# A change to a kernel

A Trainium2 kernel in raw Bass. Each change is traced through the code before it is run; then its result is given, and at the end why.

## The inputs

From the reference program:

~~~python
kernel_name = 'mk_adaln_d1_jaxref_r2_5b31fd'
~~~

The reference program's inputs, by name, type and shape:

~~~text
L0_attn_x: float32 [4, 2048, 512]
L0_attn_Wq: float32 [512, 512]
L0_attn_bq: float32 [512]
L0_attn_Wk: float32 [512, 512]
L0_attn_bk: float32 [512]
L0_attn_Wv: float32 [512, 512]
L0_attn_bv: float32 [512]
L0_attn_Wo: float32 [512, 512]
L0_attn_bo: float32 [512]
L0_ffn_w_gate: float32 [1408, 512]
L0_ffn_w_up: float32 [1408, 512]
L0_ffn_w_down: float32 [512, 1408]
L0_c: float32 [4, 512]
L0_wmod: float32 [512, 3072]
~~~

## The kernel

This version passes the check below. Parts that the changes do not touch are left out, as marked.

~~~python
from contextlib import ExitStack
import concourse.bass as bass
from concourse import mybir
ALU = mybir.AluOpType
ACT = mybir.ActivationFunctionType
AX = mybir.AxisListType
F32 = mybir.dt.float32
F16 = mybir.dt.float16
I32 = mybir.dt.int32
U32 = mybir.dt.uint32
P = 128
B, L, D = 4, 2048, 512
H, HD = 16, 32
BH = B * H
TOP = L // 5
NQ = TOP + TOP % 2
QT = -(-NQ // P)
# ... lines 18 to 31 left out
W_UP = 16.0
F_UP = 64.0
H_UP = 16.0
O_UP = 64.0
# ... lines 36 to 41 left out
def need(eng, sem, value):
    if isinstance(value, int) and value <= 0:
        return
    eng.wait_ge(sem, value)
# ... lines 46 to 52 left out
class Memory:
# ... lines 54 to 59 left out
    def sem(self, name):
        self.used.append(self.nc.alloc_semaphore(name))
        return self.used[-1]
    def sems(self, name, n):
        return [self.sem(f"{name}{k}") for k in range(n)]
    def clear_sems(self):
        self.nc.clear_and_free_semaphores(self.used)
def queries(nc, keep, io, scratch, con, proj, h_hi, h_lo):
# ... lines 68 to 72 left out
    with ExitStack() as stack:
# ... lines 74 to 94 left out
        c_loaded, wmod_loaded, bq_loaded = keep.sem("c_loaded"), keep.sems("wmod_loaded", 2), keep.sem("bq_loaded")
        proj_loaded, proj_hi, proj_lo = keep.sems("proj_loaded", 4), keep.sem("proj_hi"), keep.sem("proj_lo")
# ... lines 97 to 99 left out
        x_loaded = keep.sems("x_loaded", 3)
# ... lines 101 to 104 left out
        h_stored = keep.sems("h_stored", 2)
        q_ready, q_done, q_stored = keep.sem("q_ready"), keep.sem("q_done"), keep.sems("q_stored", 2)
# ... lines 107 to 112 left out
        with nc.Block() as block:
# ... lines 114 to 158 left out
            def _(pool):
# ... lines 160 to 165 left out
                def inverse_deviation(n):
# ... lines 167 to 172 left out
                    pool.tensor_tensor(shift[:, :], mv[:, :, 0], rstd[:, :], ALU.mult).then_inc(var_eps, 1)
                    pool.wait_ge(var_eps, n * 3 + 3)
                    pool.tensor_scalar(shift[:, :], shift[:, :], -1.0, None, ALU.mult).then_inc(rstd_done, 1)
# ... lines 176 to 189 left out
            def _(ve):
# ... lines 191 to 201 left out
                def low_of_weights(k):
                    ve.wait_ge(proj_hi, 2 * k + 2)
                    ve.scalar_tensor_tensor(out=proj[k][1][:, :, :], in0=wt[k % 2][:, :, :], scalar=W_UP,
                                            in1=proj[k][0][:, :, :], op0=ALU.mult, op1=ALU.subtract).then_inc(proj_lo, 1)
                def take_queries(n, t):
# ... lines 207 to 210 left out
                    ve.scalar_tensor_tensor(out=q32[n % 2][:, t, :], in0=mm[t][:, :], scalar=1.0 / W_UP, in1=bq[:, :],
                                            op0=ALU.mult, op1=ALU.add).then_inc(q_done, 1)
# ... lines 213 to 250 left out
            def _(act):
                def high_of_weights(k, half):
                    act.wait_ge(proj_loaded[k], 16)
                    part = slice(half * KC // 2, (half + 1) * KC // 2)
                    act.activation(proj[k][0][:, part, :], wt[k % 2][:, part, :], ACT.Copy, scale=W_UP).then_inc(proj_hi, 1)
                def center(n):
                    act.wait_ge(rstd_done, n + 1)
                    for t in range(TB):
                        last = act.activation(xt[n % 3][:, t, :], xt[n % 3][:, t, :], ACT.Identity, bias=shift[:, t:t + 1],
                                              scale=rstd[:, t:t + 1])
                    last.then_inc(xhat_done, 1)
                def modulate(n, chunks):
# ... lines 263 to 265 left out
                    for c in chunks:
                        act.wait_ge(h_turned, n * KC + c + 1)
                        act.activation(h32[:, c, :], tp[c % 2][:, :], ACT.Identity, bias=con["modT"][:, 0, c, b:b + 1],
                                       scale=con["modT"][:, 1, c, b:b + 1]).then_inc(h_done, 1)
                        if c % 2 == 1:
# ... lines 271 to 274 left out
                            act.activation(h_hi[n % 2][:, c - 1:c + 1, :], h32[:, c - 1:c + 1, :], ACT.Copy)\
# ... lines 276 to 280 left out
                def take_norms(n):
                    act.wait_ge(nrm_turned, n + 1)
                    need(act, nrm_stored, n * 16)
                    act.activation(nrmT[:, :], nps[0:H, :], ACT.Copy).then_inc(nrmT_done, 1)
# ... lines 285 to 402 left out
def keys_values(nc, keep, io, scratch, con, proj, h_hi, h_lo, early, ahead):
# ... lines 404 to 408 left out
    W = L // 2
# ... lines 410 to 429 left out
    LOAD_IN = {{3: 2, ONE_BANK: 11, ONE_BANK + 1: 14}.get(k, HALF_OF[k - 2] + 1): k for k in range(2, UNITS)}
# ... lines 431 to 434 left out
    with ExitStack() as stack:
# ... lines 436 to 441 left out
        spare = m.sb("t_spare", [P, 3 * W], F32)
# ... lines 443 to 449 left out
        f_src = [m.sb("f_src", [P, FF], F32), spare[:, 0:FF], m.sb("t_r", [P, W], F32)]
        f_amax, f_scale, f_inv = (m.sb(f"f_{k}", [P, FF // BLK], F32) for k in ("amax", "scale", "inv"))
# ... lines 452 to 454 left out
        f_hi, f_lo = ([m.sb(f"f_{k}", [P, FC, P], F16),
                       spare[:, FF + at:FF + at + FF // 2].bitcast(F16).rearrange("p (c n) -> p c n", n=P)]
                      for k, at in (("hi", 0), ("lo", FF // 2)))
        nrm, a, e = (spare[:, k * W:(k + 1) * W] for k in range(3))
# ... lines 459 to 487 left out
        h_in = keep.sems("h_in", 2)
# ... lines 489 to 491 left out
        wmod_in, mod2_ready, mod2_step, mod2_done, mod_stored = (
            keep.sems("wmod_in", 2), keep.sem("mod2_ready"), keep.sem("mod2_step"), keep.sem("mod2_done"), keep.sem("mod_stored"))
        f_loaded, f_step, f_read, f_done = keep.sems("f_loaded", 2), keep.sem("f_step"), keep.sem("f_read"), keep.sem("f_done")
        f_turned, fhi_done, flo_done, f_stored = (keep.sem("f_turned"), keep.sem("fhi_done"), keep.sem("flo_done"),
                                                  keep.sems("f_stored", 2))
# ... lines 497 to 501 left out
        summed, taken, list_moved, list_in, list_turned = (keep.sem("l_summed"), keep.sem("l_taken"), keep.sem("l_moved"),
# ... lines 503 to 534 left out
        def unit_at(s, g):
            return UNIT_IN.get((s * GROUPS + g) // KC)
        def last_unit(s, g):
            return UNIT_IN.get((s * GROUPS + g) // KC - 1)
        def turned_unit(s, g):
            return UNIT_IN.get((s * GROUPS + g) // KC - 2)
        with nc.Block() as block:
            @block.sync
            def _(sp):
                def load_unit(i):
                    t, loaded = source_of(i), f_loaded[i % 2]
# ... lines 546 to 549 left out
                    if is_down(i):
                        sp.dma_start(t[:, :], down_rows[i - GATE_UNITS]).then_inc(loaded, 16)
                    else:
                        sp.dma_start(t[:, 0:D], gate_rows[i]).then_inc(loaded, 16)
                        sp.dma_start(t[:, D:2 * D], up_rows[i]).then_inc(loaded, 16)
# ... lines 555 to 572 left out
                def next_unit(s, g):
                    i = LOAD_IN.get((s * GROUPS + g) // KC)
# ... lines 575 to 609 left out
                def load_key_rows(tiles, sems, h):
                    for k, part in enumerate((0, 1, 0)):
                        sp.dma_start(tiles[h][k * HD:(k + 1) * HD, :], scratch["k"][part, 0, h * HD:(h + 1) * HD, :]).then_inc(sems[h], 16)
                for s in range(BLOCKS):
# ... lines 614 to 632 left out
                    if s * GROUPS < max(SUM_AT) <= (s + 1) * GROUPS:
                        sp.wait_ge(taken, PARTS)
# ... lines 635 to 653 left out
            def _(pool):
# ... lines 655 to 658 left out
                def scale_unit(i):
                    n = columns(i)
                    pool.wait_ge(f_read, i + 1)
                    pool.tensor_tensor(blocks(f_quant[:, 0:n]), blocks(f_quant[:, 0:n]), per_block(f_scale[:, 0:n // BLK], n // BLK),
                                       ALU.mult).then_inc(f_done, 1)
# ... lines 664 to 680 left out
            def _(ve):
                def quantise(i, step):
# ... lines 683 to 685 left out
                    amax, scale, inv = f_amax[:, 0:nb], f_scale[:, 0:nb], f_inv[:, 0:nb]
# ... lines 687 to 692 left out
                    elif step == 1:
                        need(ve, f_done, i)
                        ve.tensor_scalar(scale, amax, 1.0 / 6.0, 1e-12, ALU.mult, ALU.max).then_inc(f_step, 1)
                    elif step == 2:
                        ve.reciprocal(inv, scale).then_inc(f_step, 1)
                    elif step == 3:
                        ve.scalar_tensor_tensor(out=blocks(src), in0=blocks(src), scalar=TIE_DOWN,
                                                in1=per_block(inv, nb), op0=ALU.mult, op1=ALU.mult).then_inc(f_step, 1)
                    elif step == 4:
                        ve.tensor_scalar(mg.bitcast(I32), src.bitcast(I32), EXP_BITS, None, ALU.bitwise_and).then_inc(f_step, 1)
                    elif step == 5:
                        ve.tensor_scalar(mg, mg, 1.0, ROUND, ALU.max, ALU.mult).then_inc(f_step, 1)
# ... lines 705 to 709 left out
                def low_of_unit(i):
                    n = columns(i)
                    ve.wait_ge(fhi_done, i + 1)
                    ve.scalar_tensor_tensor(out=f_rows[1][:, 0:n], in0=f_quant[:, 0:n], scalar=F_UP, in1=f_rows[0][:, 0:n],
                                            op0=ALU.mult, op1=ALU.subtract).then_inc(flo_done, 1)
                def take_mod(n):
# ... lines 716 to 723 left out
                    else:
# ... lines 725 to 728 left out
                        ve.scalar_tensor_tensor(out=mag[lanes, :], in0=raw[lanes, :], scalar=-1.0, in1=raw[lanes, :],
                                                op0=ALU.mult, op1=ALU.max).then_inc(mod2_step, 1)
                        ve.wait_ge(mod2_step, at + 3)
                        ve.tensor_scalar(mag[lanes, :], mag[lanes, :], 0.25, 2.0, ALU.max, ALU.mult).then_inc(mod2_step, 1)
                        ve.wait_ge(mod2_step, at + 4)
                        ve.tensor_tensor(out, sgn[lanes, :], mag[lanes, :], ALU.mult).then_inc(mod2_done, 1)
# ... lines 735 to 742 left out
                def keep_trial(k):
                    ve.wait_ge(summed_up, k + 1)
                    ve.tensor_scalar(enough[:, :], c_ps[:, 0:1], float(TOP), None, ALU.is_ge).then_inc(pick_step, 1)
                    ve.wait_ge(pick_step, k + 1)
                    ve.copy_predicated(best[:, :], enough[:, :], trial[:, :]).then_inc(settled, 1)
                def rank(g):
                    lim = best[:, :].bitcast(F32)
                    if g == 0:
# ... lines 751 to 755 left out
                        ve.tensor_tensor_scan(r[:, :], ones[:, :], e[:, :], 0.0, ALU.mult, ALU.add).then_inc(counted, 1)
                    elif g == 3:
                        ve.wait_ge(offset_ready, 1)
                        ve.tensor_scalar(left[:, :], c_ps[:, 1:2], -1.0, float(TOP), ALU.mult, ALU.add).then_inc(pick_step, 1)
# ... lines 760 to 762 left out
                        ve.scalar_tensor_tensor(out=e[:, :], in0=r[:, :], scalar=left[:, :], in1=e[:, :], op0=ALU.is_le,
                                                op1=ALU.mult).then_inc(pick_step, 1)
# ... lines 765 to 767 left out
                        ve.tensor_tensor_scan(r[:, :], ones[:, :], a[:, :], 0.0, ALU.mult, ALU.add).then_inc(counted, 1)
                    elif g == 6:
                        ve.wait_ge(offset_ready, 2)
                        ve.scalar_tensor_tensor(out=r[:, :], in0=r[:, :], scalar=c_ps[:, 3:4], in1=a[:, :], op0=ALU.add,
                                                op1=ALU.mult).then_inc(pick_step, 1)
# ... lines 773 to 791 left out
                def mark_high(p):
# ... lines 793 to 797 left out
                    ve.tensor_tensor(row_at[p % 2][:, :, :, :], row_at[p % 2][:, :, :, :],
                                     row[:, :, :].unsqueeze(2).to_broadcast([P, TILES, HIGH, QH]), ALU.mult).then_inc(marked, 1)
# ... lines 800 to 809 left out
                def rows_of_tokens():
                    ve.wait_ge(list_turned, 1)
                    turned = c_ps[:, 0:QT * BH].rearrange("p (t h) -> p t h", h=BH)
                    ve.scalar_tensor_tensor(out=con["chosen"][:, 0:QT - 1, :], in0=turned[:, 0:QT - 1, :], scalar=float(H),
                                            in1=base[:, :].unsqueeze(1).to_broadcast([P, QT - 1, BH]), op0=ALU.mult, op1=ALU.add).then_inc(early["listed"], 1)
                    ve.scalar_tensor_tensor(out=con["chosen"][0:LOW, QT - 1, :], in0=turned[0:LOW, QT - 1, :], scalar=float(H),
                                            in1=base[0:LOW, :], op0=ALU.mult, op1=ALU.add).then_inc(early["listed"], 1)
                def top_of_chunk(j):
# ... lines 818 to 820 left out
                    else:
                        ve.tensor_reduce(early["top_last"][:, :], c_ps[:, :], AX.X, ALU.max, negate=True).then_inc(warm_max, 1)
                        ve.wait_ge(warm_max, j + 1)
                        ve.tensor_scalar(early["by_group"][:, :], early["group"][:, :], early["top_last"][:, 0:1], None, ALU.mult)\
# ... lines 825 to 834 left out
                def first_head(w):
                    if w in (-6, -4):
                        u = (w + 6) // 2
                        ve.wait_ge(taken, PARTS)
# ... lines 839 to 846 left out
                ve.memset(v32[:, :, :, HD:VCOLS], 1.0 / O_UP).then_inc(ones_set, 1)
# ... lines 848 to 866 left out
                for s in range(BLOCKS):
                    for g in range(GROUPS):
# ... lines 869 to 872 left out
                        for unit, step in STEPS_AT.get(at, ()):
# ... lines 874 to 891 left out
            def _(act):
                def high_of_unit(i):
# ... lines 894 to 896 left out
                    act.activation(f_rows[0][:, 0:n], f_quant[:, 0:n], ACT.Copy, scale=F_UP).then_inc(fhi_done, 1)
                def take_sums(p):
                    act.wait_ge(summed, p + 1)
                    act.activation(blocks_of[:, p, :, :], g_ps[p % 2][0:HIGH * QH, 0:LOW * QH].rearrange("p (l h) -> p h l", h=QH),
                                   ACT.Copy).then_inc(taken, 1)
                def first_head(w):
                    if w in (0, 16):
                        u = w // 16
                        act.wait_ge(early["q_turned"], u + 1)
                        act.activation(early["q_max"][u][:, :], c_ps[0:KROWS, 0:NQ], ACT.Copy).then_inc(warm_taken, 1)
                    elif w == 15:
                        act.wait_ge(warm_rows, 1)
                        act.wait_ge(warm_copied, 1)
                        act.activation(early["q_exp"][0][KROWS:KROWS + 2, :], c_ps[0:2, 0:NQ], ACT.Copy).then_inc(warm_taken, 1)
                def take_values(s, t):
# ... lines 912 to 914 left out
                    act.activation(v32[:, :, t, 0:HD], heads_of(mm[t][:, :]), ACT.Copy, scale=1.0 / W_UP).then_inc(v_done, 1)
                act.wait_ge(bias_loaded, 32)
                for s in range(BLOCKS):
                    for g in range(GROUPS):
                        at = s * GROUPS + g
                        if g < KC:
# ... lines 921 to 923 left out
                            act.activation(k32[:, g, :], mm[g][:, :], ACT.Identity, bias=bk[:, g:g + 1],
                                           scale=1.0 / W_UP).then_inc(k_done, 1)
                        if g == KC:
                            act.wait_ge(k_done, s * KC + KC)
                            need(act, k_stored, s * 32)
                            act.activation(k_hi[:, :, :], k32[:, :, :], ACT.Copy).then_inc(khi_done, 1)
# ... lines 930 to 940 left out
            def _(pe):
# ... lines 942 to 988 left out
                def list_sums(p):
# ... lines 990 to 992 left out
                    need(pe, taken, p - 1)
# ... lines 994 to 1062 left out
def attend(nc, keep, scratch, con, ffn, early, ahead, shared, banks, then):
# ... lines 1064 to 1078 left out
    PROJECT_AT = {5: (-2, 0, False), 7: (-2, 1, True), 1: (-3, 2, True), 3: (-3, 3, False)}
    CHUNKS_AT = {0: ((1, 3), (1, 4)), 2: ((1, 5), (1, 6)), 4: ((2, 0),), 6: ((2, 1), (2, 2))}
    with ExitStack() as stack:
# ... lines 1082 to 1088 left out
        at_o = PB * PER * NQ
        o32 = shared[0:OROWS, at_o:at_o + QT * P]
        bo = early["bo"]
        o_odd = m.sb("o_odd", [P, QT, VCOLS], F32)
        o_both = m.sb("o_both", [P, QT, VCOLS], F32)
        o_inv = m.sb("o_inv", [P, QT], F32)
        o_div = m.sb("o_div", [P, QT, HD], F32)
        o_split = m.sb("o_split", [P, QT, KROWS], F16)
        oT = [m.sb(f"oT{u}", [KROWS, NQ], F16) for u in range(2)]
        wo_head = [m.sb(f"wo_head{u}", [KROWS, D], F16) for u in range(2)]
        token = m.sb("token", [P, QT, BH], U32)
        bv_head = [m.sb(f"bv_head{u}", [P, HD], F32) for u in range(2)]
        o_tile = [[part[:, 2 * t:2 * t + 2, :].rearrange("p c d -> p (c d)").bitcast(F32) for t in range(QT)]
                  for part in ffn["dn"]]
        ps_max, ps_exp, ps_out, ps_misc = banks[0:2], *banks[2:5]
# ... lines 1104 to 1110 stand in the diff
                                                   keep.sem("top_done"))
        rows_ready, rows_done = keep.sem("rows_ready"), keep.sem("rows_done")
        group_step, top_gathered = keep.sem("group_step"), keep.sem("top_gathered")
        s_ready, p_done, pv_done = keep.sem("s_ready"), keep.sem("p_done"), keep.sem("pv_done")
        qexp_done = keep.sem("qexp_done")
        o_done, o_turned, o_step, o_divided = (keep.sem("o_done"), keep.sem("o_turned"), keep.sem("o_step"),
                                               keep.sem("o_divided"))
        o_stored = keep.sems("o_stored", QT)
        o_zeroed = con["o_zeroed"]
        ahead.clear_sems()
        wo = then["wo"]
        o_rows = scratch["o"].rearrange("b l d -> (b l) d")
        o_blocks = scratch["o"].rearrange("b (j t p) d -> b j p t d", t=TB, p=P)
        v_d = scratch["v"].rearrange("b h p t r -> (b h) p t r")
        k_d = [scratch["k"][part].rearrange("b (h r) l -> (b h) r l", r=HD) for part in range(2)]
        def rows_of(t, total=NQ):
            return min(P, total - t * P)
# ... lines 1128 to 1137 left out
        def has(i, d):
            return not isinstance(i, int) or 0 <= i + d < BH
        with nc.Block() as block:
            @block.sync
            def _(sp):
                f_front, f_run = then["sync"](sp, o_divided, o_stored)
                def load_wo(h):
                    need(sp, o_proj, (h - 1) * QT)
# ... lines 1146 to 1165 left out
                def slot(i, u):
# ... lines 1167 to 1176 left out
                    if i == FRONT_IN:
                        for t in range(QT):
                            sp.wait_ge(o_stored[t], 16 * H)
                        f_front()
                    load_bv(i)
                    if i >= 1:
                        load_wo(i - 1)
                sp.wait_ge(token_set, 3)
                for i in range(BH):
                    slot(i, i % 2)
                load_wo(BH - 1)
                f_run()
            def in_turn(i, u, d):
                h = i + d
                if isinstance(i, int):
                    return (h // 2 + 1) * 16
                return (h + (2 - (u + d) % 2)) * 8
            @block.gpsimd
            def _(pool):
# ... lines 1196 to 1202 stand in the diff
                            if h % H == 0:
                                pool.wait_ge(o_zeroed, 16 * (L // N) * (h // H + 1))
                        pool.indirect_dma_start(o_rows, bass.IndirectOffsetOnAxis(ap=token[0:n, t, h:h + 1], axis=0),
                                                o_tile[h % 2][t][0:n, :], None, compute_op=ALU.add).then_inc(o_stored[t], 16)
                pool.wait_ge(token_set, 3)
                for h in range(BH):
                    if h >= 3:
                        cut_queries(pool, early, h)
                    if 1 <= h < BH - 2:
                        fetch_queries(pool, scratch, con, early, h + 2)
                    if h >= 6:
                        scatter(h - 6)
                f_constants, f_residual, f_modulate, f_scale_h, f_run = then["gpsimd"](pool)
                f_constants()
                scatter(BH - 6)
# ... lines 1218 to 1232 left out
            def _(ve):
                ve.memset(ps_out[:, :], 0.0).then_inc(o_pad, 1)
# ... lines 1235 to 1238 left out
                ve.tensor_scalar(early["bv"][:, :], early["bv"][:, :], O_UP, None, ALU.mult).then_inc(token_set, 1)
                f_hidden, f_moments, f_normalise, f_quantise, f_low_of_x, f_run = then["vector"](ve)
                def max_chunk(h, u, c):
                    t, half = c // 2, c % 2
                    ve.wait_ge(max_ready, h * CH + c + 1)
                    ps = ps_max[(u + c) % 2]
# ... lines 1245 to 1247 left out
                    else:
                        ve.tensor_reduce(top_last[:, :], ps[:, 0, :], AX.X, ALU.max, negate=True).then_inc(max_done, 1)
                        ve.wait_ge(max_done, h * CH + CH)
                        need(ve, top_gathered, h)
                        ve.tensor_scalar(by_group[:, :], group[:, :], top_last[:, 0:1], None, ALU.mult).then_inc(group_step, 1)
                def top_rows(h):
                    ve.tensor_reduce(top1[:, 0:QT - 1], top[:, :, :], AX.X, ALU.min).then_inc(top_step, 1)
                    ve.wait_ge(top_gathered, h + 1)
                    ve.tensor_reduce(top1[0:Q_LAST, QT - 1:QT], ps_misc[0:Q_LAST, 0:4], AX.X, ALU.min).then_inc(top_step, 1)
                    ve.wait_ge(top_step, h * 3 + 2)
                    need(ve, rows_ready, h)
                    ve.tensor_copy(top_parts[:, :, 0], top1[:, :]).then_inc(top_step, 1)
                    ve.wait_ge(top_step, h * 3 + 3)
                    ve.tensor_tensor(top_parts[:, :, 1], top1[:, :], top_parts[:, :, 0], ALU.subtract).then_inc(top_done, 1)
                def queries_again(h, u):
# ... lines 1263 to 1268 stand in the diff
                    ve.tensor_copy(oT[u][:, :], bank[0:KROWS, 0:NQ]).then_inc(o_back_taken, 1)
                def divide(h, u, bank, loaded):
                    ve.wait_ge(o_turned, h + 1)
                    turned = bank[:, 0:QT * OROWS].rearrange("p (t r) -> p t r", r=OROWS)
                    ve.tensor_copy(o_odd[:, :, :], turned[:, :, VTILE:OROWS]).then_inc(o_step, 1)
                    ve.wait_ge(o_step, h * 5 + 1)
                    ve.tensor_tensor(o_both[:, :, :], turned[:, :, 0:VCOLS], o_odd[:, :, :], ALU.add).then_inc(o_step, 1)
                    ve.wait_ge(o_step, h * 5 + 2)
                    ve.reciprocal(o_inv[:, :], o_both[:, :, HD]).then_inc(o_step, 1)
                    ve.wait_ge(o_step, h * 5 + 3)
                    need(ve, o_cut, h)
                    ve.tensor_tensor(o_div[:, :, :], o_both[:, :, 0:HD],
                                     o_inv[:, :].unsqueeze(2).to_broadcast([P, QT, HD]), ALU.mult).then_inc(o_divided, 1)
                    ve.wait_ge(o_divided, h + 1)
                    ve.wait_ge(bv_in[u], loaded)
# ... lines 1284 to 1294 left out
                    ve.sem_inc(top_step, 3)
                    ve.sem_inc(top_done, 1)
                    ve.sem_inc(qexp_done, 1)
                    for c in range(EARLY):
                        max_chunk(1, 1, c)
                def slot(i, u):
                    for k in range(STEPS):
                        if k == GATHER_AT and has(i, 1):
                            top_rows(i + 1)
                        for d, c in CHUNKS_AT.get(k, ()):
                            if has(i, d):
                                max_chunk(i + d, (u + d) % 2, c)
                        if k == TURN_AT and has(i, -1):
                            divide(i - 1, 1 - u, ps_misc, in_turn(i, u, -1))
                        if k == OUT_AT and has(i, 1):
# ... lines 1310 to 1315 stand in the diff
                        f_quantise(0)
                        f_moments(1, 1)
# ... lines 1318 to 1328 stand in the diff
            def _(act):
                scale = HD ** -0.5
                f_high_of_x, f_gate, f_run = then["scalar"](act)
                def take_queries(h, u):
                    act.wait_ge(q_turned, h + 1)
                    need(act, max_ready, h * CH - CH)
                    need(act, qexp_done, h - 1)
                    act.activation(q_max[u][:, :], ps_misc[0:KROWS, 0:NQ], ACT.Copy).then_inc(qsel_done, 1)
                def take_top(h, u):
                    act.wait_ge(rows_ready, h + 1)
                    need(act, s_ready, h * STEPS - STEPS)
                    act.activation(q_exp[u][KROWS:KROWS + 2, :], ps_misc[0:2, 0:NQ], ACT.Copy).then_inc(rows_done, 1)
                def exponentials(i, k):
                    act.wait_ge(s_ready, i * STEPS + k + 1)
                    need(act, pv_done, i * STEPS + k - PB + 1)
                    act.activation(p32[k % PB][:, :, :], ps_exp[:, :, 0:NQ], ACT.Exp, bias=con["p_bias"][:, 0:1],
                                   scale=scale).then_inc(p_done, 1)
                def take_output(h):
                    act.wait_ge(pv_done, h * STEPS + STEPS)
                    need(act, o_turned, h)
                    act.activation(o32[:, 0:NQ], ps_out[0:OROWS, 0:NQ], ACT.Copy).then_inc(o_done, 1)
                def take_rows(h, u, t, bank):
# ... lines 1351 to 1357 stand in the diff
                    act.wait_ge(o_pad, 2)
                def slot(i, u):
                    for k in range(STEPS):
                        exponentials(i, k)
                        if k == QUERIES_AT and has(i, 2):
                            take_queries(i + 2, u)
                        if k == OUT_AT and has(i, -1):
                            take_output(i - 1)
                        if k == ROWS_AT and has(i, 1):
# ... lines 1367 to 1386 stand in the diff
            def _(pe):
                f_turn_x, f_gate_up, f_run = then["tensor"](pe, o_taken)
                def turn_queries(h, u):
                    pe.wait_ge(q_cut, h + 1)
                    if isinstance(h, int) and h < 2:
                        need(pe, qsel_done, h)
# ... lines 1393 to 1399 stand in the diff
                                         start=True, stop=True)
                    last.then_inc(q_turned, 1)
                def scores_for_max(h, u, c, loaded):
                    t, half = c // 2, c % 2
                    if c == 0:
                        pe.wait_ge(km_in[u], loaded * 3)
# ... lines 1406 to 1412 stand in the diff
                            at = half * HALF + s * 512
                            last = pe.matmul(ps[:, s, :], q_max[u][:, t * P:(t + 1) * P], k_max[u][:, at:at + 512],
                                             start=True, stop=True)
                    else:
                        for j in range(4):
                            last = pe.matmul(ps[j * HD:j * HD + Q_LAST, 0, :], q_max[u][:, t * P:NQ],
                                             k_max[u][:, j * QUARTER:(j + 1) * QUARTER], start=True, stop=True)
                    last.then_inc(max_ready, 1)
                def gather_last(h):
                    pe.wait_ge(group_step, h + 1)
                    if isinstance(h, int):
                        pe.wait_ge(qsel_done, min(h + 2, BH))
                        if h == BH - 1:
                            pe.wait_ge(rows_done, h)
                    else:
# ... lines 1428 to 1430 left out
                    pe.matmul(ps_misc[0:HD, 0:4], same_row[:, :], by_group[:, :], start=True, stop=True).then_inc(top_gathered, 1)
                def rows(h):
# ... lines 1433 to 1435 left out
                    for t in range(QT):
                        n = rows_of(t)
                        last = pe.matmul(ps_misc[0:2, t * P:t * P + n], top_parts[0:n, t, :], con["ident16"][0:n, 0:n],
                                         start=True, stop=True)
                    last.then_inc(rows_ready, 1)
                def scores(i, u, k, loaded):
                    if k == 0:
                        pe.wait_ge(ke_in[u], loaded * 3)
# ... lines 1444 to 1450 left out
                def weigh(i, u, k, loaded):
                    if k == 0:
                        pe.wait_ge(v_in[u], loaded)
                        need(pe, o_done, i)
                    pe.wait_ge(p_done, i * STEPS + k + 1)
                    for s in range(PER):
                        t, at = k * PER + s, s * VTILE
                        last = pe.matmul(ps_out[at:at + VCOLS, 0:NQ], v_tok[u][:, t, :], p32[k % PB][:, s, :], start=k == 0,
                                         stop=k == STEPS - 1)
                    last.then_inc(pv_done, 1)
                def turn_output(h, bank):
                    pe.wait_ge(o_done, h + 1)
                    if isinstance(h, int) and h >= BH - 2:
                        if h == BH - 2:
                            pe.wait_ge(rows_done, BH)
                            pe.wait_ge(o_back_taken, BH - 2)
                    else:
                        pe.wait_ge(top_step, h * 3 + 8)
                    for t in range(QT):
# ... lines 1470 to 1489 stand in the diff
                    if has(i, d):
                        h = i + d
                        if k == 1 and has(i, 2):
                            pe.wait_ge(qsel_done, i + 3)
                        if k == 7 and has(i, 1):
# ... lines 1495 to 1502 stand in the diff
                    pe.sem_inc(rows_ready, 1)
                    for c in range(EARLY):
                        scores_for_max(1, 1, c, 16)
                    pe.wait_ge(o_pad, 2)
                def slot(i, u):
                    for k in range(STEPS):
                        scores(i, u, k, in_turn(i, u, 0))
                        if k == 1 and has(i, -1):
                            weigh(i - 1, 1 - u, STEPS - 2, None)
                            project_in_turn(i, u, k)
                            weigh(i - 1, 1 - u, STEPS - 1, None)
                        elif k > 1 and k % 2 == 1:
                            if k < STEPS - 1:
                                project_in_turn(i, u, k)
                            weigh(i, u, k - 3, in_turn(i, u, 0))
                            if k == STEPS - 1:
                                project_in_turn(i, u, k)
                            weigh(i, u, k - 2, in_turn(i, u, 0))
                        if k == GATHER_AT and has(i, 1):
                            gather_last(i + 1)
                        if k == ROWS_AT and has(i, 1):
                            rows(i + 1)
                        for n, (d, c) in enumerate(CHUNKS_AT.get(k, ())):
                            if has(i, d):
                                scores_for_max(i + d, (u + d) % 2, c, in_turn(i, u, d))
# ... lines 1528 to 1557 stand in the diff
    vec = {k: keep.sb(f"vec_{k}", [P, B, D], F32) for k in ("ga", "sb", "cb")}
    vec["gb"] = shared[:, 0:B * D].rearrange("p (b d) -> p b d", b=B)
    late = [shared[:, B * D + k * D:B * D + (k + 1) * D] for k in range(5)]
    half = keep.sb("f_half", [P, 1], F32)
    least = keep.sb("f_least", [P, FF // BLK], F32)
    xt = [keep.sb(f"f_x{u}", [P, D], F32) for u in range(2)]
    a_in = [keep.sb(f"a_in{u}", [P, D], F32) for u in range(2)]
    xn2, mg2 = (early["bridge"][0][:, k * FF:(k + 1) * FF] for k in range(2))
    xq2, hid = (early["bridge"][1][:, k * FF:(k + 1) * FF] for k in range(2))
    y, z = (t[:, 2 * FF:2 * FF + D] for t in early["bridge"])
    x2 = [keep.sb(f"x2_{k}", [P, D], F32) for k in range(2)] + late[3:5]
    stats = keep.sb("f_stats", [P, 6], F32)
    mv = keep.sb("f_mv", [P, 2], F32)
    rstd = keep.sb("f_rstd", [P, 1], F32)
    h = keep.sb("f_h", [P, D], F32)
    am1, sc1, in1 = (keep.sb(f"q1_{k}", [P, D // BLK], F32) for k in ("amax", "scale", "inv"))
# ... lines 1574 to 1577 left out
    am2, sc2, in2 = (keep.sb(f"q2_{k}", [P, FF // BLK], F32) for k in ("amax", "scale", "inv"))
# ... lines 1579 to 1586 left out
    fx_in, fa_in = keep.sems("fx_in", 2), keep.sems("fa_in", 2)
# ... lines 1588 to 1595 left out
    d_ready, z_done, res_done, out_done = keep.sem("d_ready"), keep.sem("z_done"), keep.sem("res_done"), keep.sems("out_done", 2)
# ... lines 1597 to 1623 left out
    def has(t, d):
        return not isinstance(t, int) or 0 <= t + d < NT
    def block_units(ve, t, n, src, am, sc, inv, xn, step, free, sign=1.0):
# ... lines 1627 to 1631 left out
        ve.scalar_tensor_tensor(out=sc[:, :], in0=am[:, :], scalar=1.0 / 6.0, in1=least[:, 0:nb], op0=ALU.mult,
# ... lines 1633 to 1636 left out
        ve.scalar_tensor_tensor(out=blocks(xn[:, :]), in0=blocks(src[:, :]), scalar=sign * TIE_DOWN,
                                in1=per_block(inv[:, :], nb), op0=ALU.mult, op1=ALU.mult).then_inc(step, 1)
    def add_magic(ve, t, xn, mg, step):
# ... lines 1640 to 1643 left out
        ve.tensor_scalar(mg[:, :], mg[:, :], 1.0, ROUND, ALU.max, ALU.mult).then_inc(step, 1)
# ... lines 1645 to 1696 left out
    def in_turn(t, t4):
        if isinstance(t, int):
            return (t // 2 + 1) * 16
        return (t + (2 - t4 % 2)) * 8
    def vector(ve):
# ... lines 1702 to 1710 left out
        def normalise(t, t4):
            ve.wait_ge(frs_done, t + 1)
            ve.tensor_scalar(h[:, :], x2[t4 % 4][:, :], mv[:, 0:1], rstd[:, 0:1], ALU.subtract, ALU.mult)\
# ... lines 1714 to 1734 left out
        def hidden(t, k):
            c0, n = F_COLS[k]
            ve.wait_ge(silu_done, t * NG + k + 1)
            ve.scalar_tensor_tensor(out=hid[:, c0:c0 + n], in0=ps_u[k % 2][:, 0:n], scalar=1.0 / F_UP,
                                    in1=s32[k % 2][:, 0:n], op0=ALU.mult, op1=ALU.mult).then_inc(hid_done, 1)
        def low_of_hidden(t, k):
            c0, n = T2_CHUNKS[k]
            ve.wait_ge(t_hi, turn2_at(t, k) + 1)
            ve.scalar_tensor_tensor(out=hT_lo[:, c0:c0 + n, :],
                                    in0=ps_t[(k + 1) % 2][:, 0:n * P].rearrange("p (c n) -> p c n", n=P),
                                    scalar=H_UP, in1=hT_hi[:, c0:c0 + n, :], op0=ALU.mult, op1=ALU.subtract)\
              .then_inc(t_lo, 1)
        def take_down(t, b):
            ve.wait_ge(d_ready, t + 1)
            need(ve, res_done, t)
            ve.scalar_tensor_tensor(out=z[:, :], in0=ps_d[:, :], scalar=1.0 / (F_UP * H_UP), in1=vec["gb"][:, b, :],
                                    op0=ALU.mult, op1=ALU.mult).then_inc(z_done, 1)
# ... lines 1752 to 1808 left out
    def gpsimd(pool):
# ... lines 1810 to 1815 left out
        def residual(t, t4, b):
            pool.wait_ge(fa_in[t4 % 2], in_turn(t, t4))
            if has(t, -1):
                hold(pool, x2_done, t, pool_held)
            pool.tensor_tensor(y[:, :], a_in[t4 % 2][:, :], vec["ga"][:, b, :], ALU.mult).then_inc(ga_done, 1)
            pool.wait_ge(ga_done, t + 1)
            pool.wait_ge(fx_in[t4 % 2], in_turn(t, t4))
            need(pool, res_done, t - 3)
            pool.tensor_tensor(x2[t4 % 4][:, :], xt[t4 % 2][:, :], y[:, :], ALU.add).then_inc(x2_done, 1)
        def modulate(t, b):
# ... lines 1826 to 1830 left out
            pool.tensor_tensor(h[:, :], h[:, :], vec["cb"][:, b, :], ALU.mult).then_inc(cb_done, 1)
            hold(pool, cb_done, t + 1, pool_held)
            pool.tensor_tensor(h[:, :], h[:, :], vec["sb"][:, b, :], ALU.add).then_inc(h2_done, 1)
        def scale_h(t):
            pool.wait_ge(q1_round, t + 1)
            need(pool, t_turned, turn1_at(t - 1) + 1 if has(t, -1) else 0)
            pool.tensor_tensor(blocks(xq1[:, :]), blocks(xn1[:, :]), per_block(sc1[:, :], D // BLK), ALU.mult)\
                .then_inc(q1_done, 1)
        def scale_hidden(t):
            pool.wait_ge(q2_round, t + 1)
            need(pool, t_turned, turn2_at(t - 1, 2) + 1 if has(t, -1) else 0)
            pool.tensor_tensor(blocks(xq2[:, :]), blocks(xn2[:, :]), per_block(sc2[:, :], FF // BLK), ALU.mult)\
                .then_inc(q2_done, 1)
        def result(t, t4):
            pool.wait_ge(z_done, t + 1)
            need(pool, out_done[t4 % 2], in_turn(t, t4) - 16)
# ... lines 1847 to 1871 left out
    def scalar(act):
        def high_of_x(t):
            act.wait_ge(t_turned, turn1_at(t) + 1)
            need(act, g_ready, t * NG)
            act.activation(xT_hi[:, :, :], ps_t[0][:, :].rearrange("p (c n) -> p c n", n=P), ACT.Copy).then_inc(t_hi, 1)
        def gate(t, k):
# ... lines 1878 to 1880 left out
            act.activation(s32[k % 2][:, 0:n], ps_g[k % 2][:, 0:n], ACT.Silu, scale=1.0 / F_UP).then_inc(silu_done, 1)
        def high_of_hidden(t, k):
# ... lines 1883 to 1885 left out
            act.activation(hT_hi[:, c0:c0 + n, :], ps_t[(k + 1) % 2][:, 0:n * P].rearrange("p (c n) -> p c n", n=P),
                           ACT.Copy, scale=H_UP).then_inc(t_hi, 1)
        def magic(t):
            act.wait_ge(q2_step, t * QS + 5)
            act.activation(mg2[:, :], mg2[:, :], ACT.Copy, scale=ROUND).then_inc(q2_step, 1)
# ... lines 1891 to 1914 left out
    def tensor(pe, projected):
# ... lines 1916 to 1949 left out
                    turn_x(turn)
                pe.wait_ge(t_lo, turn2_at(t, k) + 1)
                for c in range(c0, c0 + n):
                    w_hi, w_lo = ffn["dn"][0], ffn["dn"][1]
                    pe.matmul(ps_d[:, :], hT_hi[:, c, :], w_hi[:, c, :], start=c == 0, stop=False)
                    pe.matmul(ps_d[:, :], hT_hi[:, c, :], w_lo[:, c, :], start=False, stop=False)
                    last = pe.matmul(ps_d[:, :], hT_lo[:, c, :], w_hi[:, c, :], start=False, stop=c == FC - 1)
            last.then_inc(d_ready, 1)
        def slot(t, t4, b1, b2, b_z):
            if at(t, 0):
                return
            if at(t, 1) or at(t, 2):
                turn_x(t)
            if at(t, 1):
                for k in range(NG):
# ... lines 1965 to 1971 stand in the diff
                turn_hidden(t - 2, 1)
            gate_up(t, 0)
            if has(t, -2):
                turn_hidden(t - 2, 2)
            gate_up(t, 1)
            gate_up(t, 2)
            if has(t, -2):
                down(t - 2, t + 1 if has(t, 1) else None)
        def last():
            for t in (NT - 2, NT - 1):
                for k in range(len(T2_CHUNKS)):
                    turn_hidden(t, k)
                down(t)
        def run():
            drive(pe, slot, last)
        return turn_x, gate_up, run
    return {"wo": proj[3], "sync": sync, "vector": vector, "gpsimd": gpsimd, "scalar": scalar, "tensor": tensor}
def build(nc, io):
    with ExitStack() as top:
        keep = Memory(nc, top)
# ... lines 1992 to 2017 left out
        early_q = {
# ... lines 2019 to 2031 left out
            "q_in": keep.sems("q_in", 2),
            "km_in": keep.sems("km_in", 2),
            "ke_in": keep.sems("ke_in", 2),
            "v_in": keep.sems("v_in", 2),
# ... lines 2036 to 2049 left out
        banks = [keep.ps(f"pair{k}", [P, 2, 512]) for k in range(3)] + [keep.ps(f"bank{k}", [P, 512]) for k in range(2)]
# ... lines 2051 to 2076 left out
~~~

## The check

Each version is built for the chip and then run in the instruction-level simulator with its race detector on. The run must end, and the outputs must be finite and agree with the reference within bounds. A version can fail by a data race, a semaphore race, a deadlock, NaN or inf, wrong values, a read of memory that it has not written, or a refusal by the build. The simulator fills memory that was never written with NaN and refuses most reads of bytes that still belong to an earlier tile.

## Change 1, to the kernel above

~~~diff
--- before.py
+++ after.py
@@ -1104,7 +1104,7 @@
         o_pad, token_set = keep.sem("o_pad"), keep.sem("token_set")
         wo_in, bv_in = keep.sems("wo_in", 2), keep.sems("bv_in", 2)
         o_cut, o_back, o_back_taken = keep.sem("o_cut"), keep.sem("o_back"), keep.sem("o_back_taken")
-        o_proj, o_taken = keep.sem("o_proj"), keep.sem("o_taken")
+        o_proj, o_taken = keep.sem("o_proj"), keep.sems("o_taken", 2)
         km_in, ke_in, v_in = (early[k] for k in ("km_in", "ke_in", "v_in"))
         qsel_done = keep.sem("qsel_done")
         max_ready, max_done, top_step, top_done = (keep.sem("max_ready"), keep.sem("max_done"), keep.sem("top_step"),
@@ -1196,7 +1196,7 @@
                 def scatter(h):
                     for t in range(QT):
                         n = rows_of(t, TOP)
-                        pool.wait_ge(o_taken, h * QT + t + 1)
+                        pool.wait_ge(o_taken[t % 2], h * 2 + t // 2 + 1)
                         if t == 0:
                             for k in range(QT):
                                 need(pool, o_stored[k], 16 * h)
@@ -1263,6 +1263,11 @@
                     ve.wait_ge(qsel_done, h + 1)
                     need(ve, s_ready, h * STEPS - STEPS)
                     ve.tensor_copy(q_exp[u][0:KROWS, :], q_max[u][:, :]).then_inc(qexp_done, 1)
+                def take_rows(h, u, t, bank):
+                    n = rows_of(t, TOP)
+                    ve.wait_ge(o_proj, h * QT + t + 1)
+                    need(ve, o_stored[t], h * 16 - 16)
+                    ve.tensor_scalar(o_tile[u][t][0:n, :], bank[0:n, :], 1.0 / (W_UP * O_UP), None, ALU.mult).then_inc(o_taken[1], 1)
                 def take_back(h, u, bank):
                     ve.wait_ge(o_back, h + 1)
                     need(ve, o_proj, h * QT - QT)
@@ -1310,6 +1315,10 @@
                             queries_again(i + 1, 1 - u)
                         if k == BACK_AT and has(i, -2):
                             take_back(i - 2, u, ps_misc)
+                        if k in PROJECT_AT:
+                            d, t, misc = PROJECT_AT[k]
+                            if t % 2 and has(i, d):
+                                take_rows(i + d, (u + d) % 2, t, ps_misc if misc else ps_max[1 - u][:, 1, :])
                     if isinstance(i, int) and i == BH - 2:
                         f_moments(0, 0)
                         f_normalise(0, 0)
@@ -1318,11 +1327,16 @@
                 def last():
                     f_low_of_x(0)
                     f_normalise(1, 1)
+                    take_rows(BH - 3, 1, 3, ps_misc)
                     take_back(BH - 2, 0, ps_misc)
                     divide(BH - 1, 1, ps_out, in_turn(BH - 1, 1, 0))
                     f_quantise(1)
                     f_hidden(0, 0)
+                    for t in (1, 3):
+                        take_rows(BH - 2, 0, t, ps_misc)
                     take_back(BH - 1, 1, ps_out)
+                    for t in (1, 3):
+                        take_rows(BH - 1, 1, t, ps_misc)
                     f_run()
                 drive(ve, first, slot, last)
             @block.scalar
@@ -1351,7 +1365,7 @@
                     n = rows_of(t, TOP)
                     act.wait_ge(o_proj, h * QT + t + 1)
                     need(act, o_stored[t], h * 16 - 16)
-                    act.activation(o_tile[u][t][0:n, :], bank[0:n, :], ACT.Copy, scale=1.0 / (W_UP * O_UP)).then_inc(o_taken, 1)
+                    act.activation(o_tile[u][t][0:n, :], bank[0:n, :], ACT.Copy, scale=1.0 / (W_UP * O_UP)).then_inc(o_taken[0], 1)
                 def first():
                     act.sem_inc(qsel_done, 2)
                     act.sem_inc(rows_done, 1)
@@ -1367,20 +1381,19 @@
                             take_top(i + 1, 1 - u)
                         if k in PROJECT_AT:
                             d, t, misc = PROJECT_AT[k]
-                            if has(i, d):
+                            if t % 2 == 0 and has(i, d):
                                 take_rows(i + d, (u + d) % 2, t, ps_misc if misc else ps_max[1 - u][:, 1, :])
                 def last():
                     take_rows(BH - 3, 1, 2, ps_max[0][:, 0, :])
                     f_high_of_x(0)
                     take_output(BH - 1)
-                    take_rows(BH - 3, 1, 3, ps_misc)
                     f_gate(0, 0)
-                    for t in range(QT):
-                        take_rows(BH - 2, 0, t, ps_misc if t % 2 else ps_max[0][:, 0, :])
+                    for t in (0, 2):
+                        take_rows(BH - 2, 0, t, ps_max[0][:, 0, :])
                     f_gate(0, 1)
                     f_gate(0, 2)
-                    for t in range(QT):
-                        take_rows(BH - 1, 1, t, ps_misc if t % 2 else ps_max[0][:, 0, :])
+                    for t in (0, 2):
+                        take_rows(BH - 1, 1, t, ps_max[0][:, 0, :])
                     f_run()
                 drive(act, first, slot, last)
             @block.tensor
@@ -1393,7 +1406,7 @@
                     else:
                         pe.wait_ge(rows_done, h - 1)
                     if not isinstance(h, int) or h >= 5:
-                        pe.wait_ge(o_taken, (h - 5) * QT + 2)
+                        pe.wait_ge(o_taken[1], (h - 5) * 2 + 1)
                     for t in range(QT):
                         n = rows_of(t)
                         last = pe.matmul(ps_misc[0:KROWS, t * P:t * P + n], q_split[u][0:n, t, :], con["ident16"][0:n, 0:n],
@@ -1406,7 +1419,7 @@
                         pe.wait_ge(qsel_done, h + 1)
                     need(pe, max_done, h * CH + c - 1)
                     if c == 1 and (not isinstance(h, int) or h >= 4):
-                        pe.wait_ge(o_taken, (h - 4) * QT + 1)
+                        pe.wait_ge(o_taken[0], (h - 4) * 2 + 1)
                     ps = ps_max[(u + c) % 2]
                     if c < FULL:
                         for s in range(2):
@@ -1470,20 +1483,20 @@
                         last = pe.transpose(bank[:, t * OROWS:(t + 1) * OROWS], o32[:, t * P:(t + 1) * P],
                                             con["ident"][0:OROWS, 0:OROWS])
                     last.then_inc(o_turned, 1)
-                def turn_back(h, bank, taken):
+                def turn_back(h, bank, by, taken):
                     pe.wait_ge(o_cut, h + 1)
-                    need(pe, o_taken, taken)
+                    need(pe, o_taken[by], taken)
                     for t in range(QT):
                         n = rows_of(t)
                         last = pe.matmul(bank[0:KROWS, t * P:t * P + n], o_split[0:n, t, :], con["ident16"][0:n, 0:n],
                                          start=True, stop=True)
                     last.then_inc(o_back, 1)
-                def project(h, u, t, bank, loaded, taken):
+                def project(h, u, t, bank, loaded, by, taken):
                     n = rows_of(t, TOP)
                     if t == 0:
                         pe.wait_ge(wo_in[u], loaded * 3)
                         pe.wait_ge(o_back_taken, h + 1)
-                    need(pe, o_taken, taken)
+                    need(pe, o_taken[by], taken)
                     pe.matmul(bank[0:n, :], oT[u][:, t * P:t * P + n], wo_head[u][:, :], start=True, stop=True).then_inc(o_proj, 1)
                 def project_in_turn(i, u, k):
                     d, t, misc = PROJECT_AT[k]
@@ -1495,8 +1508,8 @@
                             pe.wait_ge(rows_done, i + 2)
                         if k == 7 and not has(i, 1):
                             pe.wait_ge(o_divided, i)
-                        taken = {0: h * QT, 1: 0, 2: 0, 3: 0}[t]
-                        project(h, (u + d) % 2, t, ps_misc if misc else ps_max[1 - u][:, 1, :], in_turn(i, u, d), taken)
+                        taken = h * 2 if t == 0 else 0
+                        project(h, (u + d) % 2, t, ps_misc if misc else ps_max[1 - u][:, 1, :], in_turn(i, u, d), 1, taken)
                 def first():
                     pe.sem_inc(max_ready, CH)
                     pe.sem_inc(top_gathered, 1)
@@ -1528,30 +1541,29 @@
                             if k == QUERIES_AT and n == 0 and has(i, 2):
                                 turn_queries(i + 2, u)
                         if k == BACK_AT and has(i, -2):
-                            turn_back(i - 2, ps_misc, (i - 3) * QT + 3)
+                            turn_back(i - 2, ps_misc, 0, (i - 3) * 2 + 2)
                         if k == TURN_AT and has(i, -1):
                             turn_output(i - 1, ps_misc)
                 def last():
                     spare = ps_max[0][:, 0, :]
-                    def project_last(h, t, taken):
-                        project(h, h % 2, t, ps_misc if t % 2 else spare, in_turn(h, h % 2, 0), taken)
+                    def project_last(h, t):
+                        project(h, h % 2, t, ps_misc if t % 2 else spare, in_turn(h, h % 2, 0), t % 2, h * 2 + t // 2)
                     weigh(BH - 1, 1, STEPS - 2, None)
-                    project_last(BH - 3, 2, (BH - 3) * QT + 1)
+                    project_last(BH - 3, 2)
                     f_turn_x(0)
                     weigh(BH - 1, 1, STEPS - 1, None)
-                    project_last(BH - 3, 3, (BH - 3) * QT + 2)
+                    project_last(BH - 3, 3)
                     pe.wait_ge(con["f_in"], 4 * 16)
                     f_gate_up(0, 0)
-                    turn_back(BH - 2, ps_misc, (BH - 2) * QT)
+                    turn_back(BH - 2, ps_misc, 1, (BH - 2) * 2)
                     turn_output(BH - 1, ps_out)
                     f_gate_up(0, 1)
-                    project_last(BH - 2, 0, (BH - 2) * QT - 1)
-                    for t in range(1, QT):
-                        project_last(BH - 2, t, (BH - 2) * QT + t - 1)
-                    turn_back(BH - 1, ps_out, 0)
+                    for t in range(QT):
+                        project_last(BH - 2, t)
+                    turn_back(BH - 1, ps_out, 0, 0)
                     f_gate_up(0, 2)
                     for t in range(QT):
-                        project_last(BH - 1, t, (BH - 1) * QT + t - 1)
+                        project_last(BH - 1, t)
                     f_run()
                 drive(pe, first, slot, last)
 def feed_forward(nc, keep, io, scratch, con, proj, ffn, early, shared, banks):
@@ -1965,7 +1977,8 @@
                     gate_up(1, k)
                 return
             if at(t, 2):
-                pe.wait_ge(projected, BH * QT)
+                for by in range(2):
+                    pe.wait_ge(projected[by], BH * 2)
             if has(t, -2):
                 turn_hidden(t - 2, 0)
             if has(t, -2):
~~~

### Trace

1. Hunks in order.
- 1104: `o_taken` becomes two semaphores, `keep.sems("o_taken", 2)`.
- 1196: the pool's `scatter` waits on `o_taken[t % 2]` at `h * 2 + t // 2 + 1`.
- 1263, 1310, 1318: the vector engine gains `take_rows` for odd t. It reads a bank, writes `o_tile[u][t]` and increments `o_taken[1]`. It is called in the slot and in `last`.
- 1351, 1367: the scalar engine keeps even t and increments `o_taken[0]`.
- 1393, 1406: `turn_queries` waits on `o_taken[1]`, `scores_for_max` on `o_taken[0]`.
- 1470 to 1528: `turn_back` and `project` take a `by` index, with new thresholds.
- 1965: `projected` is waited on twice.

2. Sizes and banks. TOP = 2048 // 5 = 409, NQ = 410 and QT = 4, so t = 0, 2 go to the scalar engine and t = 1, 3 to the vector engine. `ps_max` is two bank pairs, `ps_exp` a pair, and `ps_out` and `ps_misc` one bank each. By `PROJECT_AT`, slot i projects:
- k = 1: head i-3, t = 2, `ps_misc`;
- k = 3: head i-3, t = 3, `ps_max[1-u]` bank 1;
- k = 5: head i-2, t = 0, `ps_max[1-u]` bank 1;
- k = 7: head i-2, t = 1, `ps_misc`.

3. Counts. Does each semaphore have one incrementing engine, in head order? The scalar engine gives `o_taken[0]` the order (h,0), (h,2), and the vector engine gives `o_taken[1]` the order (h,1), (h,3). After (h,t) the count is h*2 + t//2 + 1. For h = 0, `scatter` waits 1, 1, 2, 2 on semaphores 0, 1, 0, 1. The final wait `BH * 2` on both covers all 4*BH rows. These agree.

4. Operands of the new `tensor_scalar`: one fp32 PSUM input, an fp32 SBUF output, two immediates or None. The PSUM notes of the Trainium skill let VectorE read PSUM, so it is legal. `o_tile` is the same tile as before, and the `o_stored[t]` guard at `h * 16 - 16` moves along with it.

5. `ps_max[1-u]` bank 1. Before k = 3, chunk 4 of head i+1 wrote this pair: (u+1+4) % 2 = 1-u. Chunk 6 at k = 2 waits `max_done` at h*7 + 5, which covers chunks 0 to 4, and itself uses only bank 0. At k = 5, t = 0 needs t = 3 of head i-3 taken: `taken = h * 2` with by = 1 is (i-2)*2, exactly that. At k = 6, chunk 1 of head i+2 waits `o_taken[0]` at (i-2)*2 + 1, which is t = 0 of head i-2. Both reuses are closed by those waits.

6. `ps_misc` in a middle slot. The t = 1 rows of head i-3 are written at k = 7 of slot i-1. `turn_queries(i + 2)` then waits `o_taken[1]` at (i+2-5)*2 + 1 = (i-3)*2 + 1, which is that row. The k = 1 projection waits `qsel_done` at i+3, hence the queries, hence the vector engine's read. `turn_back(i - 2)` waits `o_taken[0]` at (i-3)*2 + 2, which is t = 2 of head i-3. The middle trips hold.

7. `ps_misc` where `has(i, 2)` is false, that is slots BH-2 and BH-1. What then orders the k = 1 projection after the t = 1 read? At i = BH-2 the previous slot ended with `project(BH-5, ..., t = 1, ps_misc)`. Its reader is now the vector engine, `take_rows(BH-5, u, 1, ps_misc)` at k = 7 of slot BH-3, giving `o_taken[1]` = (BH-5)*2 + 1. No `turn_queries` follows in slot BH-2, because `has(i, 2)` asks for BH < BH. At k = 1 the guard `if k == 1 and has(i, 2)` is skipped for the same reason, and `taken = h * 2 if t == 0 else 0` is 0 for t = 2, so `need` emits nothing. The t = 0 branch of `project` is not entered. The projection into `ps_misc` has no wait of its own on the vector engine's read.

8. Do earlier waits on the PE queue order it? Between the two projections PE issues `weigh`, `scores(BH-2, 0)`, chunks 3 and 4 of head BH-1, `scores(BH-2, 1)` and `weigh(BH-3, STEPS - 2)`.
- Chunk 4 waits `max_done` at h*7 + 3, so only chunks 0 to 2. The vector engine handles chunk 2 at k = 6 of slot BH-3, before its k = 7 `take_rows`. A later chunk would prove the order, but chunk 5 comes at k = 2.
- `weigh` waits `p_done`, set by the scalar engine's exponentials.
- Some waits in `scores` are left out (1444 to 1450). Its printed hazards are the keys and the scalar engine's use of `ps_exp`, and nothing printed links that engine to the odd-row read: `exponentials` waits `s_ready` and `pv_done`, and the even `take_rows` waits `o_proj` and an `o_stored` of head h-2.

Before the change this read was on the scalar engine, ahead of `exponentials(BH-2, 0)` in its FIFO, so `p_done` could carry the order. Moving t = 1 to the vector engine removes that cover without putting a wait in its place.

9. Could the vector engine's position still make it safe? Its read starts once `o_proj` reaches (BH-5)*4 + 2, and it may also stay held up by the `o_stored` wait. PE does not look back. So the TensorE write of t = 2 and the VectorE read of t = 1 share bank `ps_misc` and the same partitions with no order. The PSUM notes call two engines on one bank and quadrant a collision, and the t = 2 data can also replace rows not yet copied.

10. Slot BH-1 repeats it: t = 1 of head BH-4 was written at k = 7 of slot BH-2, then t = 2 of BH-4 at k = 1. Here there are not even chunks at k = 0.

11. The ending. `project_last(BH-3, 3)` waits `o_taken[1]` at (BH-3)*2 + 1, which covers the t = 1 read in `ps_misc`. `turn_back(BH-2)` waits (BH-2)*2, t = 3 of BH-3. `project_last(BH-2, 1)` and later ones alternate spare/misc with matching parity and count h*2 + t//2. These are right.

12. Deadlock. The new slot reads follow the projections PE issues in the same k, and those projections wait only on earlier vector work. In `last`, `f_hidden(0, 0)` before the rows of BH-2 needs `f_gate(0, 0)`, which both PE and the scalar engine place earlier. The pool's tail (1218 to 1232) is left out, so its order against `f_quantise(1)` cannot be checked. No cycle shows in the printed lines.

13. Weighing. Thresholds, operands and the steady loop hold. The fault is the missing wait at k = 1 of slots BH-2 and BH-1, where the only link to the odd-row reader vanishes with `turn_queries`. It is unordered on any schedule as far as the printed waits show, and a race detector should report it before values or the tail matter. The forecast is a data race on `ps_misc`.

Verdict before the run: it fails with a data race (chance of passing: 12 in 100).

### Result

The version failed with a data race.

~~~text
PsumBankConflict: PSUM bank conflict (core 0): PE WRITE(bank1) and the earlier DVE READ(bank1) both use PSUM bank 7, partitions 0-31, and nothing orders them: the earlier instruction is DVE instruction #2203 and engine PE is only synchronized with DVE instructions through #2202.
Prior Instruction I-10900 : DVE TensorScalarPtr wait:S[o_stored1]>=928 out=[dt.float32@dn1_set+512:[[2816, 128], [1, 512]]] in=[dt.float32@bank1_set:[[512, 128], [1, 512]], 0.0009765625] op0=AluOpType.mult reverse0=False op1=AluOpType.bypass reverse1=False apply_transpose=False is_tensor_scalar_addr=False is_scalar_tensor_tensor=False is_tensor_tensor_scan=False negate_second_output=False  update:S[o_taken1]++1
Current Instruction I-13821 :  PE Matmult out=[dt.float32@bank1_set:[[512, 128], [1, 512]]] in=[dt.float16@wo_head1_set:[[512, 96], [1, 512]], dt.float16@oT1_set+256:[[410, 96], [1, 128]]] start_tensor_calc=True stop_tensor_calc=True tile_size=(128, 128) tile_position=(0, 0)  update:S[o_proj]++1
~~~

## Trying a fix

Step 7 found it: `o_stored1` >= 928 means head 59 (BH-5), `dn1_set+512` is its t = 1 tile, and PE's `oT1_set+256` is t = 2 in slot 62. Step 10's slot 63 needs the same wait: `o_taken[1]` at `h * 2 + 1`.

~~~diff
--- before.py
+++ after.py
@@ -1507,4 +1507,6 @@
                         if k == 7 and has(i, 1):
                             pe.wait_ge(rows_done, i + 2)
+                        if k == 1 and not has(i, 2):
+                            pe.wait_ge(o_taken[1], h * 2 + 1)
                         if k == 7 and not has(i, 1):
                             pe.wait_ge(o_divided, i)
~~~

The counts become 119 for head 59 and 121 for head 60, each reached by the t = 1 read of the preceding slot, so both late projections follow it. That read needs only earlier projections and scatters, so no cycle appears. The other bank reuses, tail included, carry matching waits. The risk left is the unprinted pool tail, whose scatters must let the vector engine's rows of BH-3 proceed before `f_quantise(1)`. Chance of passing: 85 in 100.

The patched version passed the check.

The pass confirms that the two waits close the conflict without a deadlock or a wrong value, and that the pool's left-out tail lets the rows of BH-3 proceed; the patched version was not run on a chip. It cures the fault and keeps the split of rows over two engines. The odd-row read also stands behind the earlier work in the vector engine's queue, which the forecast does not name. Its sentence on the other bank reuses rests in part on left-out lines, such as 1444 to 1450 and the lines that choose the banks of `feed_forward`; the check reported no conflict there.

## Why change 1 failed

The rule is in the message ("nothing orders them") and in the Trainium skill's PSUM page: a TensorE write at the same time as a VectorE read in one bank and quadrant raises `PSUM_COLLISION`, and colliding reads return wrong data. In the passing kernel the scalar engine did this read ahead of its next exponentials; likely a `p_done` wait among the left-out lines of `scores` carried the order. A chip is exposed too (not run).

The trace in hindsight. The forecast before the run was right. Steps 7 and 8 decided it. The `o_stored` wait that step 9 names stands on the read in the message; the message does not say whether it held the read up.

The first `weigh` in step 8's list of PE work is `weigh(i, u, k - 2, ...)` after the k = 7 projection; it waits only on earlier scalar work. Step 8's "`p_done` could carry the order" rests on left-out lines: the printed `weigh(BH-3, STEPS - 2)` waits for an exponential issued before that `take_rows`.

Step 10's slot 63 is not named by the message; the patched version covers it as well. Step 12's "wait only on earlier vector work" is too narrow: the k = 7 projection also waits on `rows_done` from the scalar engine where `has(i, 1)` holds, and the even projections ahead of it in PE's queue wait on `wo_in` (t = 0) and, from the scalar engine, `qsel_done` (k = 1). The patched version's pass shows no deadlock, and clears step 11, in the simulator.

To carry over. When a PSUM reader moves to another engine, find what orders the next access by a different engine to that bank and quadrant after the moved read, be it a direct wait or a chain of waits through other engines. Redo this for the last loop trips, where waits guarded by conditions such as `has(i, 2)` disappear.
